# A change to a kernel

A Trainium2 kernel in Tile for eight cores. Each change is traced through the code before it is run; then its result is given, and at the end why.

## The reference

~~~python
import numpy as np
import jax
import jax.numpy as jnp
def _softmax(x, axis=-1):
    return jax.nn.softmax(x, axis=axis)
def _gelu(x):
    return jax.nn.gelu(x, approximate=True)
def _silu(x):
    return jax.nn.silu(x)
def _sigmoid(x):
    return jax.nn.sigmoid(x)
def _layernorm(x, axis=-1, eps=1e-5):
    m = jnp.mean(x, axis=axis, keepdims=True)
    v = jnp.var(x, axis=axis, keepdims=True)
    return (x - m) / jnp.sqrt(v + eps)
def _scatter_add(tgt, idx, src, axis=0):
    return tgt.at[idx].add(src)
def _segment_sum(src, seg, n):
    return jax.ops.segment_sum(src, seg, n)
kernel_name = 'mk_conv_preact_d2_conv_nchw128_485cb5'
def setup_float32(seed: int = 0):
    np.random.seed(seed)
    _w = jnp.asarray
    def _rec_inputs():
        import jax
        import jax.numpy as jnp
        _gk = jax.random.key(0)
        x = -0.000125 + 0.9999 * jax.random.normal(jax.random.fold_in(_gk, 1), (16, 128, 128, 128), jnp.float32)
        return x
    x = _rec_inputs()
    def _L0_conv_setup():
        import jax, jax.numpy as jnp
        import numpy as np
        B, DIM, H, W = (16, 128, 128, 128)
        HID = 2 * DIM
        K = 3
        def _conv1x1(x, w, b):
            return jnp.einsum('bchw,oc->bohw', x, w) + b[None, :, None, None]
        key = jax.random.key(0)
        ks = jax.random.split(key, 10)
        s = 0.05
        return {'x': jax.random.normal(ks[0], (B, DIM, H, W), dtype=jnp.float32), 'w_in': jax.random.normal(ks[1], (HID, DIM), dtype=jnp.float32) * s, 'b_in': jax.random.normal(ks[2], (HID,), dtype=jnp.float32) * s, 'kg_w1': jax.random.normal(ks[3], (HID, HID), dtype=jnp.float32) * s, 'kg_b1': jax.random.normal(ks[4], (HID,), dtype=jnp.float32) * s, 'kg_w2': jax.random.normal(ks[5], (HID * K * K, HID), dtype=jnp.float32) * s, 'kg_b2': jax.random.normal(ks[6], (HID * K * K,), dtype=jnp.float32) * s, 'w_out': jax.random.normal(ks[7], (DIM, HID), dtype=jnp.float32) * s, 'b_out': jax.random.normal(ks[8], (DIM,), dtype=jnp.float32) * s}
    _L0_conv_all = _L0_conv_setup()
    _L0_conv_in = {k: v for k, v in _L0_conv_all.items() if k in ('w_in', 'b_in', 'kg_w1', 'kg_b1', 'kg_w2', 'kg_b2', 'w_out', 'b_out', )}
    del _L0_conv_all
    def _L1_conv_setup():
        import jax, jax.numpy as jnp
        import numpy as np
        B, C, H, W = (4, 128, 256, 256)
        key = jax.random.key(0)
        k = jax.random.split(key, 6)
        x = jax.random.normal(k[0], (B, C, H, W), dtype=jnp.float32)
        freq_mask = jax.random.uniform(k[1], (1, C, 1, 1), dtype=jnp.float32)
        amp_w = jax.random.normal(k[2], (C, C), dtype=jnp.float32) * 0.05
        amp_b = jax.random.normal(k[3], (C,), dtype=jnp.float32) * 0.05
        phase_w = jax.random.normal(k[4], (C, C), dtype=jnp.float32) * 0.05
        phase_b = jax.random.normal(k[5], (C,), dtype=jnp.float32) * 0.05
        return {'x': x, 'freq_mask': freq_mask, 'amp_w': amp_w, 'amp_b': amp_b, 'phase_w': phase_w, 'phase_b': phase_b}
    _L1_conv_all = _L1_conv_setup()
    _L1_conv_in = {k: v for k, v in _L1_conv_all.items() if k in ('freq_mask', 'amp_w', 'amp_b', 'phase_w', 'phase_b', )}
    del _L1_conv_all
    return {
        "x": x,
        "L0_conv_w_in": _L0_conv_in["w_in"],
        "L0_conv_b_in": _L0_conv_in["b_in"],
        "L0_conv_kg_w1": _L0_conv_in["kg_w1"],
        "L0_conv_kg_b1": _L0_conv_in["kg_b1"],
        "L0_conv_kg_w2": _L0_conv_in["kg_w2"],
        "L0_conv_kg_b2": _L0_conv_in["kg_b2"],
        "L0_conv_w_out": _L0_conv_in["w_out"],
        "L0_conv_b_out": _L0_conv_in["b_out"],
        "L1_conv_freq_mask": _L1_conv_in["freq_mask"],
        "L1_conv_amp_w": _L1_conv_in["amp_w"],
        "L1_conv_amp_b": _L1_conv_in["amp_b"],
        "L1_conv_phase_w": _L1_conv_in["phase_w"],
        "L1_conv_phase_b": _L1_conv_in["phase_b"],
    }
def reference_float32(x, L0_conv_w_in, L0_conv_b_in, L0_conv_kg_w1, L0_conv_kg_b1, L0_conv_kg_w2, L0_conv_kg_b2, L0_conv_w_out, L0_conv_b_out, L1_conv_freq_mask, L1_conv_amp_w, L1_conv_amp_b, L1_conv_phase_w, L1_conv_phase_b):
    import jax
    import jax.numpy as jnp
    def _L0_conv_ref(x, w_in, b_in, kg_w1, kg_b1, kg_w2, kg_b2, w_out, b_out):
        import jax, jax.numpy as jnp
        import numpy as np
        B, DIM, H, W = (16, 128, 128, 128)
        HID = 2 * DIM
        K = 3
        def _conv1x1(x, w, b):
            return jnp.einsum('bchw,oc->bohw', x, w) + b[None, :, None, None]
        b, _, h, w = x.shape
        xh = _conv1x1(x, w_in, b_in)
        c = xh.shape[1]
        pooled = jnp.mean(xh, axis=(2, 3))
        hcx = jax.nn.relu(pooled @ kg_w1.T + kg_b1)
        kernels = (hcx @ kg_w2.T + kg_b2).reshape(b, c, K, K)
        x_r = xh.reshape(1, b * c, h, w)
        k_r = kernels.reshape(b * c, 1, K, K)
        y = jax.lax.conv_general_dilated(x_r, k_r, window_strides=(1, 1), padding=((1, 1), (1, 1)), feature_group_count=b * c, dimension_numbers=('NCHW', 'OIHW', 'NCHW'))
        y = y.reshape(b, c, h, w)
        y = y * jnp.tanh(jax.nn.softplus(y))
        return _conv1x1(y, w_out, b_out)
    def _L1_conv_ref(x, freq_mask, amp_w, amp_b, phase_w, phase_b):
        import jax, jax.numpy as jnp
        import numpy as np
        B, C, H, W = (4, 128, 256, 256)
        xf = jnp.fft.fftshift(jnp.fft.fft(x, axis=1), axes=1) * freq_mask
        amp = jnp.einsum('bchw,oc->bohw', xf.real, amp_w) + amp_b[None, :, None, None]
        ph = jnp.einsum('bchw,oc->bohw', xf.imag, phase_w) + phase_b[None, :, None, None]
        xc = jax.lax.complex(amp, ph)
        xi = jnp.fft.ifft(jnp.fft.ifftshift(xc, axes=1), axis=1)
        return jax.nn.relu(jnp.real(xi))
    def _gn(v, G=32, eps=1e-5):
        B_, C_, H_, W_ = v.shape
        g = v.reshape(B_, G, C_ // G, H_, W_)
        m = jnp.mean(g, axis=(2, 3, 4), keepdims=True)
        s = jnp.var(g, axis=(2, 3, 4), keepdims=True)
        return ((g - m) / jnp.sqrt(s + eps)).reshape(v.shape)
    def _ln_c(v, eps=1e-6):
        m = jnp.mean(v, axis=1, keepdims=True)
        s = jnp.var(v, axis=1, keepdims=True)
        return (v - m) / jnp.sqrt(s + eps)
    def _ln_t(v, eps=1e-5):
        m = jnp.mean(v, axis=-1, keepdims=True)
        s = jnp.var(v, axis=-1, keepdims=True)
        return (v - m) / jnp.sqrt(s + eps)
    def _to_tokens(v):
        B_, C_, H_, W_ = v.shape
        return v.reshape(B_, C_, H_ * W_).transpose(0, 2, 1)
    def _from_tokens(t, like):
        B_, C_, H_, W_ = like.shape
        return t.transpose(0, 2, 1).reshape(B_, C_, H_, W_)
    x = x + _L0_conv_ref(_gn(x), L0_conv_w_in, L0_conv_b_in, L0_conv_kg_w1, L0_conv_kg_b1, L0_conv_kg_w2, L0_conv_kg_b2, L0_conv_w_out, L0_conv_b_out)
    x = x + _L1_conv_ref(_gn(x), L1_conv_freq_mask, L1_conv_amp_w, L1_conv_amp_b, L1_conv_phase_w, L1_conv_phase_b)
    return x
_drawn_inputs = setup_float32
def setup_float32(seed=0):
    import zlib
    import numpy as np
    out = dict(_drawn_inputs(seed))
    spreads = {}
    factors = {'L0_conv_b_in': 3.519,
     'L0_conv_kg_w1': 3.404,
     'L0_conv_kg_b1': 2.901,
     'L1_conv_amp_b': 26.813,
     'L1_conv_phase_b': 24.029}
    for name, (base, spread) in spreads.items():
        noise = np.random.default_rng([zlib.crc32(name.encode()), seed]).standard_normal(out[name].shape)
        drawn = base * np.exp(spread * noise) if base else spread * noise
        out[name] = jnp.asarray(drawn.astype(out[name].dtype))
    for name, factor in factors.items():
        out[name] = (out[name] * factor).astype(out[name].dtype)
    return out
def setup_inputs():
    return {k: jnp.asarray(v).astype(jnp.bfloat16) for k, v in setup_float32(0).items()}
def reference(**inputs):
    out = reference_float32(**{k: v.astype(jnp.float32) for k, v in inputs.items()})
    return jax.tree.map(lambda v: v.astype(jnp.bfloat16), out)
~~~

## The kernel

This version passes the check below. Parts that the changes do not touch are left out, as marked.

~~~python
import numpy as np
from concourse import mybir, bass
from concourse.libnrt import PhysicalAddress, get_dma_mask_from_physical
from concourse.replica_groups import logical_to_physical_core_id
BF = mybir.dt.bfloat16
F32 = mybir.dt.float32
AF = mybir.ActivationFunctionType
ALU = mybir.AluOpType
AX = mybir.AxisListType
ET = mybir.EngineType
NI, C, HID, NT = 16, 128, 256, 9
RPC, W = 16, 128
PX = RPC * W
NB, NU = 2, 12
GN_EPS = 1e-5
ALL8 = [list(range(8))]
BATCHES = [(0, 2), (2, 5), (5, 10), (10, 16)]
RING = 10
def input_shard_spec():
    return {}
def _constants():
    k = np.arange(128)
# ... lines 23 to 36 left out
                def val(h, w):
                    hh, ww = 16 * r + h + dy - 1, w + dx - 1
                    return 0.0 if (0 <= hh < 128 and 0 <= ww < 128) else -1.0
# ... lines 40 to 46 left out
def kernel(tc, ins, outs):
# ... lines 48 to 56 left out
    with ExitStack() as es:
        P = lambda name, bufs, **kw: es.enter_context(tc.tile_pool(name=name, bufs=bufs, **kw))
        cp = P("const", 1)
        wk = P("work", 2)
# ... lines 61 to 65 left out
        def small(shape, dt, name, tag=None, bufs=None):
            kw = {} if bufs is None else {"bufs": bufs}
            return sm.tile(shape, dt, name=name, tag=tag or name, **kw)
        def psmall(name):
            return ps.tile([128, 512], F32, name=name, tag="ps")
        E_TOP, E_BOT = ((pid + 7) % 8) * RPC + RPC - 1, ((pid + 1) % 8) * RPC
        xt = {}
        def load_x(i, eng, halo=True):
            xt[i] = cp.tile([128, 18, W], BF, name=f"x{i}", tag="xr", bufs=RING)
            eng.dma_start(out=xt[i][:, 1:17, :], in_=x[i, :, bass.ds(pid * RPC, RPC), :])
            if halo:
                load_halo(i, eng)
        def load_halo(i, eng):
            eng.dma_start(out=xt[i][:, 0, :], in_=x[i, :, bass.ds(E_TOP, 1), :].rearrange("c h w -> c (h w)"))
            eng.dma_start(out=xt[i][:, 17, :], in_=x[i, :, bass.ds(E_BOT, 1), :].rearrange("c h w -> c (h w)"))
        def where(i):
            for bi, (a, b) in enumerate(BATCHES):
                if a <= i < b:
                    return bi, i - a
        lst = [small([128, b - a, 3], F32, f"lst{a}", tag=f"lst{a}", bufs=1) for a, b in BATCHES]
        def xflat(i):
            return xt[i][:, 1:17, :].rearrange("p h w -> p (h w)")
        def stat_sum(i):
            bi, j = where(i)
            junk = wk.tile([128, PX], BF, name=f"jk{i}", tag="e")[:] if i < 2 else xflat(i)
            nc.vector.tensor_scalar(out=junk, in0=xflat(i), scalar1=1.0, scalar2=0.0, op0=ALU.mult, op1=ALU.add, accum_out=lst[bi][:, j, 0:1])
        def stat_sq(i, k, dve=False):
            bi, j = where(i)
            v = xflat(i)[:, k * 1024:(k + 1) * 1024]
            acc_ = lst[bi][:, j, 1 + k:2 + k]
            if dve:
                junk = wk.tile([128, PX], BF, name=f"jk{i}_{k}", tag="e")
                nc.vector.scalar_tensor_tensor(out=junk[:, 0:1024], in0=v, scalar=1.0, in1=v, op0=ALU.mult, op1=ALU.mult, accum_out=acc_)
            else:
                junk = wk.tile([128, 1024], BF, name=f"ja{i}_{k}", tag="jq", bufs=1)
                nc.scalar.activation(out=junk[:], in_=v, func=AF.Square, accum_out=acc_)
        batch_ev = {}
        def batch_exchange(bi):
            a, b = BATCHES[bi]
            n = b - a
            every = small([128, 8, n, 3], F32, f"ev_b{bi}", tag="ev", bufs=1)
            with tc.collective(replica_groups=ALL8, shared_outs=[every[:]], sems=1) as cc:
                cc.remote_dma_broadcast_einops(every[:].rearrange("p r n k -> p r (n k)"), lst[bi][:].rearrange("p n k -> p (n k)"), remote_sem=cc.sems[0], repeat="R p f -> S p R f")
                cc.wait_inc(cc.sems[0], 16, acquire=[every[:]])
            batch_ev[bi] = every
        I32 = mybir.dt.int32
        def rsqrt_of_var(g0, g1, name, n):
            v = small([128, n, 1], F32, f"v_{name}", tag=f"v{n}")
            nc.vector.tensor_tensor(out=v[:], in0=g0, in1=g0, op=ALU.mult)
            nc.vector.tensor_tensor(out=v[:], in0=g1, in1=v[:], op=ALU.subtract)
            nc.vector.tensor_scalar(out=v[:], in0=v[:], scalar1=0.0, scalar2=GN_EPS, op0=ALU.max, op1=ALU.add)
            y = small([128, n, 1], F32, f"s_{name}", tag=f"s{n}")
            t = small([128, n, 1], F32, f"rt_{name}", tag=f"rt{n}")
            nc.vector.tensor_scalar(out=t[:].bitcast(I32), in0=v[:].bitcast(I32), scalar1=1, scalar2=None, op0=ALU.logical_shift_right)
            nc.vector.tensor_scalar(out=y[:].bitcast(I32), in0=t[:].bitcast(I32), scalar1=-1.0, scalar2=float(0x5F3759DF), op0=ALU.mult, op1=ALU.add)
            for _ in range(3):
                nc.vector.tensor_tensor(out=t[:], in0=y[:], in1=y[:], op=ALU.mult)
                nc.vector.scalar_tensor_tensor(out=t[:], in0=t[:], scalar=-0.5, in1=v[:], op0=ALU.mult, op1=ALU.mult)
                nc.vector.scalar_tensor_tensor(out=y[:], in0=t[:], scalar=1.5, in1=y[:], op0=ALU.add, op1=ALU.mult)
            return y
        man = es.enter_context(tc.manual_schedule(engines={ET.PE, ET.Activation, ET.DVE, ET.Pool, ET.SP}))
        load_x(0, nc.sync, halo=False)
        load_x(1, nc.sync, halo=False)
        base = cp.tile([128, 4, 128], F32, name="base")
        nc.scalar.dma_start(out=base[:], in_=base_d[:, :, :])
        win = wk.tile([128, 2, C], BF, name="win", tag="yb0")
        nc.scalar.dma_start(out=win[:], in_=ins["L0_conv_w_in"].rearrange("(h o) c -> o h c", h=2))
        w1 = wk.tile([128, 2, HID], BF, name="w1", tag="yb0")
        nc.scalar.dma_start(out=w1[:], in_=ins["L0_conv_kg_w1"].rearrange("(h o) c -> o h c", h=2))
        w2 = []
        for h in range(2):
            w2.append(wk.tile([128, NT, HID], BF, name=f"w2_{h}", tag="wt"))
            nc.gpsimd.dma_start(out=w2[h][:], in_=ins["L0_conv_kg_w2"].rearrange("(h o t) j -> o h t j", h=2, t=NT)[:, h])
        vec = cp.tile([128, 8], BF, name="vec")
        for j, (nm, n) in enumerate([("L0_conv_b_in", 2), ("L0_conv_kg_b1", 2)]):
            nc.scalar.dma_start(out=vec[:, 2 * j:2 * j + 2], in_=ins[nm].rearrange("(h p) -> p h", h=2))
        binr = cp.tile([16, HID], BF, name="binr")
        nc.gpsimd.dma_start(out=binr[:], in_=ins["L0_conv_b_in"].rearrange("(a n) -> a n", a=1).broadcast_to((16, HID)))
        def load_b2(name, eng):
            t = small([16, 2304], BF, f"b2r_{name}", tag="bk", bufs=1)
            eng.dma_start(out=t[:], in_=ins["L0_conv_kg_b2"].rearrange("(a n) -> a n", a=1).broadcast_to((16, 2304)))
            return t
        b2r0 = load_b2("b0", nc.gpsimd)
        load_halo(0, nc.sync)
        border_f = wk.tile([128, 284], F32, name="border_f", tag="x1", bufs=3)
        nc.sync.dma_start(out=border_f[:], in_=border_d[bass.ds(pid, 1), :, :].rearrange("a p f -> p (a f)"))
        mask = cp.tile([128, 2], F32, name="mask")
        nc.sync.dma_start(out=mask[:], in_=mask_d[bass.ds(pid, 1), :, :].rearrange("a p f -> p (a f)"))
        for j, nm in enumerate(["L0_conv_b_out", "L1_conv_amp_b", "L1_conv_phase_b"]):
            nc.sync.dma_start(out=vec[:, 4 + j:5 + j], in_=ins[nm].rearrange("(p a) -> p a", a=1))
        nc.sync.dma_start(out=vec[:, 7:8], in_=ins["L1_conv_freq_mask"].rearrange("a c b d -> c (a b d)"))
        wout = wk.tile([128, 2, HID], BF, name="wout", tag="x1", bufs=3)
# ... lines 158 to 160 left out
        ones = cp.tile([128, 128], BF, name="ones")
# ... lines 162 to 164 left out
        bkT = [cp.tile([128, HID], BF, name=f"bkT{j}") for j in range(3)]
        for j in range(3):
            nc.vector.memset(bkT[j][:], 0.0)
        identb = cp.tile([128, 128], BF, name="identb")
        nc.vector.tensor_copy(out=identb[:], in_=base[:, 3, :])
        def transpose_blocks(dst, blocks, name, eng):
            pt = pc.tile([128, 4, 128], BF, name=name, tag="pc")
            n = len(blocks)
            for j in range(n):
                nc.tensor.transpose(pt[:, j, :], blocks[j], identb[:])
            if eng is nc.scalar:
                nc.scalar.copy(out=dst, in_=pt[:, 0:n, :])
            else:
                nc.vector.tensor_copy(out=dst, in_=pt[:, 0:n, :])
        winT = cp.tile([128, 2, 128], BF, name="winT")
        w1T = cp.tile([128, 4, 128], BF, name="w1T")
        w2T = cp.tile([128, 36, 128], BF, name="w2T")
        woutT = cp.tile([128, 2, 128], BF, name="woutT")
# ... lines 183 to 198 left out
        vf = cp.tile([128, 8], F32, name="vf")
        nc.vector.tensor_copy(out=vf[:], in_=vec[:])
        border = cp.tile([128, 284], BF, name="border")
        nc.vector.tensor_copy(out=border[:], in_=border_f[:])
        s_all = cp.tile([128, NI], F32, name="s_all")
        kd = {bi: dp.tile([b - a, NU, HID], BF, name=f"kd{a}") for bi, (a, b) in enumerate(BATCHES) if bi}
        bkd = {bi: dp.tile([b - a, NT, HID], BF, name=f"bkd{a}") for bi, (a, b) in enumerate(BATCHES) if bi}
        bps = {}
        def hidden(bi):
# ... lines 208 to 213 left out
            red = small([128, n, 1], F32, f"red_{nm}", tag=f"red{n}")
            nc.vector.tensor_reduce(out=red[:, :, 0], in_=every[:, :, :, 0].rearrange("p r n -> p n r"), axis=AX.X, op=ALU.add)
            g = small([128, n, 3], F32, f"g_{nm}", tag=f"g{n}")
            nc.vector.tensor_reduce(out=g[:], in_=pg[:, 0:24 * n].rearrange("p (r n k) -> p n k r", r=8, k=3), axis=AX.X, op=ALU.add)
            nc.vector.tensor_tensor(out=g[:, :, 1:2], in0=g[:, :, 1:2], in1=g[:, :, 2:3], op=ALU.add)
            s = rsqrt_of_var(g[:, :, 0:1], g[:, :, 1:2], nm, n)
            zf = small([128, n, 1], F32, f"zf_{nm}", tag=f"zf{n}")
            nc.vector.scalar_tensor_tensor(out=zf[:], in0=red[:], scalar=1.0 / (8 * PX), in1=g[:, :, 0:1], op0=ALU.mult, op1=ALU.subtract)
            z = small([128, n, 1], BF, f"z_{nm}", tag=f"z{n}")
            nc.vector.tensor_tensor(out=z[:], in0=zf[:], in1=s[:], op=ALU.mult)
            yield
# ... lines 225 to 239 left out
        def shifted_bias(bi, zm):
            n = BATCHES[bi][1] - BATCHES[bi][0]
            pb = psmall(f"pb_b{bi}")
            nc.tensor.matmul(pb[0:n, 0:HID], lhsT=zm[:, :, 0], rhs=winT[:].rearrange("p h o -> p (h o)"), start=True, stop=True)
            bp = small([16, HID], BF, f"bp_b{bi}", tag="bp", bufs=1)
            nc.vector.tensor_tensor(out=bp[0:n, :], in0=pb[0:n, 0:HID], in1=binr[0:n, :], op=ALU.add)
            bps[bi] = bp
        def batch(bi):
            a, b = BATCHES[bi]
            n = b - a
            nm = f"b{bi}"
            for r in hidden(bi):
                if r is None:
                    yield
            ph, zm = r
            hcx = small([128, 2, n], BF, f"hcx_{nm}", tag=f"hcx{n}")
            for h in range(2):
                nc.vector.tensor_scalar(out=hcx[:, h, :], in0=ph[:, h * n:(h + 1) * n], scalar1=vf[:, 2 + h:3 + h], scalar2=0.0, op0=ALU.add, op1=ALU.max)
            b2r = load_b2(nm, nc.gpsimd)
            yield
            shifted_bias(bi, zm)
            yield
            ksb = small([16, NU, HID], BF, f"ksb_{nm}", tag="ksb", bufs=1)
            b2v = b2r[:].rearrange("p (o t) -> p t o", t=NT)
            for t0 in range(0, NT, 2):
                nt = min(2, NT - t0)
                pk = psmall(f"pk_{nm}_{t0}")
                for jh in range(2):
                    nc.tensor.matmul(pk[0:n, 0:nt * HID], lhsT=hcx[:, jh, :], rhs=w2v[:, jh, t0:t0 + nt], start=(jh == 0), stop=(jh == 1))
                o = t0 if t0 < 6 else t0 + 3
                nc.vector.tensor_tensor(out=ksb[0:n, o:o + nt, :], in0=pk[0:n, 0:nt * HID].rearrange("p (t o) -> p t o", t=nt), in1=b2v[0:n, t0:t0 + nt, :], op=ALU.add)
                yield
            bk = small([16, NT, HID], BF, f"bk_{nm}", tag="bk", bufs=1)
            for q, o in enumerate((0, 3, 9)):
                nc.vector.tensor_tensor(out=bk[0:n, 3 * q:3 * q + 3], in0=ksb[0:n, o:o + 3], in1=bps[bi][0:n, :].rearrange("p (a o) -> p a o", a=1).broadcast_to((n, 3, HID)), op=ALU.mult)
                yield
            nc.sync.dma_start(out=bkd[bi][:], in_=bk[0:n, :, :])
            winograd(ksb[0:n], nm)
            nc.sync.dma_start(out=kd[bi][:], in_=ksb[0:n])
            yield
        def winograd(k, nm):
            n = k.shape[0]
            e02 = small([128, 3, HID], BF, f"e02_{nm}", tag="e02", bufs=1)
            nc.vector.tensor_tensor(out=e02[0:n], in0=k[:, 0:3], in1=k[:, 9:12], op=ALU.add)
            nc.vector.tensor_tensor(out=k[:, 6:9], in0=e02[0:n], in1=k[:, 3:6], op=ALU.subtract)
            nc.vector.tensor_tensor(out=k[:, 3:6], in0=e02[0:n], in1=k[:, 3:6], op=ALU.add)
            nc.vector.tensor_scalar(out=k[:, 3:9], in0=k[:, 3:9], scalar1=0.5, scalar2=None, op0=ALU.mult)
        kbs = {}
        b2d = b2r0[0:1, :].rearrange("p (o t) -> p t o", t=NT)
        def kernel_bias(pts, k, t0, nt):
            nc.tensor.matmul(pts[k][:, 0:nt * HID], lhsT=ones[0:1, :], rhs=b2d[:, t0:t0 + nt, :], start=True, stop=False)
        def direct(i, hb, pts=None, tap_engines="vvvvv"):
            kb = kbs[i] = wk.tile([128, NU, HID], BF, name=f"kb{i}", tag="kb", bufs=1)
# ... lines 293 to 321 left out
        def load_kernels(i):
            bi, j = where(i)
            kbs[i] = wk.tile([128, NU, HID], BF, name=f"kb{i}", tag="kb", bufs=1)
            nc.gpsimd.dma_start(out=kbs[i][:], in_=kd[bi][j:j + 1].broadcast_to((128, NU, HID)))
            nc.gpsimd.dma_start(out=bkT[i % 3][0:NT, :], in_=bkd[bi][j])
        def weight_tensor(i):
            kb = kbs[i]
            ws = wk.tile([128, HID], BF, name=f"ws{i}", tag="ws")
            nc.vector.tensor_scalar(out=ws[:], in0=winT[:].rearrange("p h o -> p (h o)"), scalar1=s_all[:, i:i + 1], scalar2=None, op0=ALU.mult)
            wt = wts[i] = wk.tile([128, NU, HID], BF, name=f"wt{i}", tag="wt")
            eng = nc.vector if i < 3 else nc.gpsimd
            for sl in ((slice(0, 128), slice(128, 256)) if i == 0 else (slice(0, 256),)):
                eng.tensor_tensor(out=wt[:, :, sl], in0=kb[:, :, sl], in1=ws[:, sl].rearrange("p (a o) -> p a o", a=1).broadcast_to((128, NU, sl.stop - sl.start)), op=ALU.mult)
        def weight_bias(i):
            pbias = psmall(f"pbias{i}")
            for h in range(2):
                nc.tensor.matmul(pbias[:, h:h + 1], lhsT=bkT[i % 3][:, h * 128:(h + 1) * 128], rhs=ones[:, 0:1], start=True, stop=True)
            bias = biases[i] = small([128, 2], F32, f"bias{i}", tag="bias")
            nc.vector.tensor_copy(out=bias[:], in_=pbias[:, 0:2])
        ds = {}
        def xform_tiles(i):
            if i not in ds:
                ds[i] = (wk.tile([128, 16, W], BF, name=f"e{i}", tag="e"), wk.tile([128, 2, 8, W], BF, name=f"d{i}", tag="d"))
        def xform_e(i, half):
            xform_tiles(i)
            if half == 0:
                nc.vector.tensor_scalar(out=xt[i][:, 0, :], in0=xt[i][:, 0, :], scalar1=mask[:, 0:1], scalar2=None, op0=ALU.mult)
            else:
                nc.vector.tensor_scalar(out=xt[i][:, 17, :], in0=xt[i][:, 17, :], scalar1=mask[:, 1:2], scalar2=None, op0=ALU.mult)
            a = 8 * half
            nc.vector.tensor_tensor(out=ds[i][0][:, a:a + 8, :], in0=xt[i][:, a:a + 8, :], in1=xt[i][:, a + 2:a + 10, :], op=ALU.subtract)
        def xform_d(i, u, eng):
            xform_tiles(i)
            eng.tensor_tensor(out=ds[i][1][:, u], in0=xt[i][:, 2:17:2, :], in1=xt[i][:, 1:16:2, :], op=ALU.subtract if u else ALU.add)
        hs = {}
        pend = []
        def flush_mish():
            while pend:
                i, b, h, yb = pend.pop()
                nc.scalar.activation(out=yb[:], in_=yb[:], func=AF.Mish, bias=biases[i][:, h:h + 1], scale=1.0)
                hs[i, b, h] = yb
        def conv(i, b, h, fill=()):
            wt, (de, d12) = wts[i], ds[i]
            rows = {0: de[:, 8 * b:8 * b + 8:2, :], 3: de[:, 8 * b + 1:8 * b + 8:2, :], 1: d12[:, 0, 4 * b:4 * b + 4, :], 2: d12[:, 1, 4 * b:4 * b + 4, :]}
            hsl = slice(h * 128, (h + 1) * 128)
            yb = wk.tile([128, 8, W], BF, name=f"yb{i}_{b}_{h}", tag=f"yb{h}")
            bkt = bkT[i % 3][:, hsl]
            m = {}
            for n, u in enumerate((1, 2, 0, 3)):
                pt = pc.tile([128, 4, W], F32, name=f"pc{i}_{b}_{h}_{u}", tag="pc")
                last = 2 if u in (1, 2) else None
                for k, dx in enumerate((1, 0, 2)):
                    lo, hi = max(0, 1 - dx), W - max(0, dx - 1)
                    nc.tensor.matmul(pt[:, :, lo:hi], lhsT=wt[:, u * 3 + dx, hsl], rhs=rows[u][:, :, lo + dx - 1:hi + dx - 1], start=(k == 0), stop=(k == last))
                if u in (1, 2):
                    m[u] = wk.tile([128, 4, W], BF, name=f"m{i}_{b}_{h}_{u}", tag=f"m{u}")
                    nc.scalar.copy(out=m[u][:], in_=pt[:])
                else:
                    par = 0 if u == 0 else 1
                    if u == 0 and b == 0:
                        nc.tensor.matmul(pt[:, 0, 1:W - 1], lhsT=bkt, rhs=border[:, 32:158], start=False, stop=False)
                    if u == 3 and b == NB - 1:
                        nc.tensor.matmul(pt[:, 3, 1:W - 1], lhsT=bkt, rhs=border[:, 158:284], start=False, stop=False)
                    nc.tensor.matmul(pt[:, :, 0:W:W - 1], lhsT=bkt, rhs=border[:, b * 16 + par * 8:b * 16 + par * 8 + 8].rearrange("p (a b) -> p a b", a=4), start=False, stop=True)
                    if u == 0:
                        nc.vector.tensor_tensor(out=yb[:, 0:8:2, :], in0=pt[:], in1=sd[u][:], op=ALU.add)
                    else:
                        nc.vector.tensor_tensor(out=yb[:, 1:8:2, :], in0=sd[u][:], in1=pt[:], op=ALU.subtract)
                if u == 2:
                    flush_mish()
                    sd = {0: wk.tile([128, 4, W], BF, name=f"s{i}_{b}_{h}", tag="s"), 3: wk.tile([128, 4, W], BF, name=f"t{i}_{b}_{h}", tag="t")}
                    nc.vector.tensor_tensor(out=sd[0][:], in0=m[1][:], in1=m[2][:], op=ALU.add)
                    nc.vector.tensor_tensor(out=sd[3][:], in0=m[1][:], in1=m[2][:], op=ALU.subtract)
                for f in fill[n]:
                    f()
            pend.append((i, b, h, yb))
        x1s, acc = {}, {}
        def outproj(i, b, j):
            if b == 0 and j == 0:
                x1s[i] = wk.tile([128, PX], BF, name=f"x1_{i}", tag="x1", bufs=3)
                acc[i] = small([128, 2, 4], F32, f"acc{i}", tag="acc", bufs=4)
            q = 2 * b + j
            pt = po.tile([128, 512], F32, name=f"po{i}_{q}", tag="po")
            for h in range(2):
                nc.tensor.matmul(pt[:], lhsT=woutT[:, h, :], rhs=hs[i, b, h][:].rearrange("p a b -> p (a b)")[:, j * 512:(j + 1) * 512], start=(h == 0), stop=(h == 1))
            x1 = x1s[i][:, q * 512:(q + 1) * 512]
            nc.vector.scalar_tensor_tensor(out=x1, in0=pt[:], scalar=vf[:, 4:5], in1=xt[i][:, 1 + 4 * q:5 + 4 * q, :].rearrange("p a b -> p (a b)"), op0=ALU.add, op1=ALU.add, accum_out=acc[i][:, 0, q:q + 1])
            junk = wk.tile([128, 512], BF, name=f"jq{i}_{q}", tag="jq", bufs=1)
            nc.scalar.activation(out=junk[:], in_=x1, func=AF.Square, accum_out=acc[i][:, 1, q:q + 1])
        evs = {}
        class Exchange:
            def __init__(self, i, j):
                self.i, self.j = i, j
                self.every = None if i is None else small([128, 8, 2, 4], F32, f"evg{i}", tag="evg", bufs=3)
                self.rv = None if j is None else [wk.tile([128, 7, PX // 2], BF, name=f"rv{j}_{b}", tag="recv", bufs=4) for b in range(NB)]
                self.np = 4 if j == NI - 1 else 2
                shared = [t[:] for t in (self.every, *(self.rv or ())) if t is not None]
                self.cm = tc.collective(replica_groups=ALL8, shared_outs=shared, sems=1 + self.np)
                self.cc = self.cm.__enter__()
            def send(self, y):
                cc, rv, j, n = self.cc, self.rv, self.j, self.np
                w = PX // n
                piece = lambda b: rv[b * w // (PX // 2)][:, :, b * w % (PX // 2):b * w % (PX // 2) + w]
                for arm in tc.SwitchCoreId([ET.Pool, ET.SP], n=128):
                    r = arm.logical % 8
                    if r == 0:
                        cc.wait_entry_barrier(synchronizes=[t[:] for t in rv])
                        nc.sync.dma_start(out=out[j, :, 0:RPC, :].rearrange("c h w -> c (h w)"), in_=y[:])
                        for b in range(n):
                            cc.wait_inc(cc.sems[1 + b], 7 * 8, acquire=[piece(b)])
                            o = out[j, :, RPC:128, :].rearrange("c (r h) w -> c r (h w)", r=7)[:, :, b * w:(b + 1) * w]
                            nc.sync.dma_start(out=o, in_=piece(b))
                    else:
                        tgt = logical_to_physical_core_id(arm.logical - r, arm.pa.node_id)
                        pa = PhysicalAddress.from_phys(tgt, node_id=arm.pa.node_id)
                        m = get_dma_mask_from_physical(arm.pa.phys, tgt)
                        bits = [b for b in range(16) if m >> b & 1][:8]
                        for b in range(n):
                            cc.remote_dma(piece(b)[:, r - 1, :], y[:, b * w:(b + 1) * w], remote_sem=cc.sems[1 + b], pid=pa.pnc, routing_id=pa.rid, dma_engine_mask=sum(1 << b for b in bits))
            def stats(self):
                cc, i, every = self.cc, self.i, self.every
                cc.remote_dma_broadcast_einops(every[:].rearrange("p r k q -> p r (k q)"), acc[i][:].rearrange("p k q -> p (k q)"), remote_sem=cc.sems[0], repeat="R p f -> S p R f")
                cc.wait_inc(cc.sems[0], 16, acquire=[every[:]])
                evs[i] = every
            def close(self):
                self.cm.__exit__(None, None, None)
        l1 = {}
        def prep1(i):
            pg = psmall(f"pg_g{i}")
            nc.tensor.matmul(pg[:, 0:64], lhsT=base[:, 2, :], rhs=evs[i][:].rearrange("p r k q -> p (r k q)"), start=True, stop=True)
            g = small([128, 1, 2], F32, f"gg{i}", tag="gg")
            nc.vector.tensor_reduce(out=g[:, 0, :], in_=pg[:, 0:64].rearrange("p (r k q) -> p k r q", r=8, k=2), axis=AX.XY, op=ALU.add)
            s = rsqrt_of_var(g[:, :, 0:1], g[:, :, 1:2], f"g{i}", 1)
            sm_ = small([128, 1], F32, f"smn{i}", tag="smn")
            nc.vector.tensor_tensor(out=sm_[:], in0=s[:, 0, :], in1=g[:, 0, 0:1], op=ALU.mult)
            m1 = small([128, 128], BF, f"m1_{i}", tag="m1")
            nc.vector.tensor_scalar(out=m1[:], in0=mT[:], scalar1=s[:, 0, :], scalar2=None, op0=ALU.mult)
            l1[i] = (m1, sm_)
        def prep2(i):
            m1, sm_ = l1[i]
            pb = psmall(f"pb1_{i}")
            nc.tensor.matmul(pb[:, 0:1], lhsT=mT[:], rhs=sm_[:], start=True, stop=True)
            b1 = small([128, 1], F32, f"b1_{i}", tag="b1")
            nc.vector.tensor_tensor(out=b1[:], in0=c1[:], in1=pb[:, 0:1], op=ALU.subtract)
            l1[i] = (m1, b1)
        def layer1(i, q):
            m1, b1 = l1[i]
            sl = slice(q * 512, (q + 1) * 512)
            pt = po.tile([128, 512], F32, name=f"pl{i}_{q}", tag="po")
            nc.tensor.matmul(pt[:], lhsT=m1[:], rhs=x1s[i][:, sl], start=True, stop=True)
            r = wk.tile([128, 512], BF, name=f"r{i}_{q}", tag="r")
            nc.scalar.activation(out=r[:], in_=pt[:], func=AF.Relu, bias=b1[:], scale=1.0)
            nc.vector.tensor_tensor(out=x1s[i][:, sl], in0=r[:], in1=x1s[i][:, sl], op=ALU.add)
        mT = cp.tile([128, 128], F32, name="mT")
        c1 = cp.tile([128, 1], F32, name="c1")
        def static_l1():
            awpf = wk.tile([128, 4, 128], F32, name="awpf", tag="x1", bufs=3)
            nc.vector.tensor_copy(out=awpf[:, 0:2, :], in_=wout[:, 1, :].rearrange("p (a n) -> p a n", a=2))
            t1 = awpf[:, 2:4, :]
            transpose_blocks(woutT[:], [wout[:, 0, h * 128:(h + 1) * 128] for h in range(2)], "twout", nc.vector)
            yield
            pm = psmall("pm1")
            for a in range(2):
                nc.tensor.matmul(pm[:, a * 128:(a + 1) * 128], lhsT=awpf[:, a, :], rhs=base[:, a, :], start=True, stop=True)
            nc.vector.tensor_scalar(out=t1.rearrange("p a n -> p (a n)"), in0=pm[:, 0:256], scalar1=vf[:, 7:8], scalar2=1.0 / 128, op0=ALU.mult, op1=ALU.mult)
            yield
            pm = psmall("pm2")
            for a in range(2):
                nc.tensor.matmul(pm[:, 0:128], lhsT=base[:, a, :], rhs=t1[:, a, :], start=(a == 0), stop=(a == 1))
            nc.vector.tensor_copy(out=mT[:], in_=pm[:, 0:128])
            abpb = cp.tile([128, 2], F32, name="abpb")
            nc.vector.tensor_scalar(out=abpb[:, 0:1], in0=vf[:, 5:6], scalar1=1.0 / 128, scalar2=None, op0=ALU.mult)
            nc.vector.tensor_scalar(out=abpb[:, 1:2], in0=vf[:, 6:7], scalar1=-1.0 / 128, scalar2=None, op0=ALU.mult)
            yield
            pm = psmall("pm3")
            for a in range(2):
                nc.tensor.matmul(pm[:, 0:1], lhsT=base[:, a, :], rhs=abpb[:, a:a + 1], start=(a == 0), stop=(a == 1))
            nc.vector.tensor_copy(out=c1[:], in_=pm[:, 0:1])
            yield
        F = lambda f, *a: (lambda: f(*a))
# ... lines 502 to 505 left out
        pts = [pc.tile([128, 512], F32, name=f"pk0_{k}", tag="pc") for k in range(5)]
# ... lines 507 to 515 left out
        for img in range(2):
            hb.append(cp.tile([128, 2, 128], BF, name=f"hb{img}"))
# ... lines 518 to 521 left out
        for _ in range(5):
            next(d0)
        for _ in d0:
# ... lines 525 to 527 left out
        exs = {}
        def open_ex(i):
            exs[i] = Exchange(i if i < NI else None, i - 1 if i > 0 else None)
        def exchange(p):
            exs[p].stats()
            if p > 0:
                exs[p].send(x1s[p - 1])
            exs[p].close()
        from collections import defaultdict
        plan = [defaultdict(list) for _ in range(NI)]
        def put(i, s, *fs):
            if i < NI:
                plan[i][s].extend(fs)
        def put_steps(i, s, make, n):
            box = []
            def step():
                if not box:
                    box.append(make())
                next(box[0], None)
            for k in range(n):
                put(i + (s + k) // 16, (s + k) % 16, step)
            return i + (s + n) // 16, (s + n) % 16
        def put_stat(i, s, j):
            put(i, s, F(stat_sum, j), F(stat_sq, j, 0))
            put(i, s + 1, F(stat_sq, j, 1))
# ... lines 553 to 556 left out
        put_steps(0, 2, lambda: direct(1, hb[1], None, "sssss"), 10)
        put_steps(0, 6, static_l1, 4)
        put(0, 12, F(weight_tensor, 1))
        put(0, 14, F(weight_bias, 1))
        li, ls = put_steps(0, 11, lambda: batch(1), 13)
        put(1, 10, F(load_kernels, 2))
        put(1, 15, F(weight_tensor, 2), F(weight_bias, 2), F(load_kernels, 3))
        put_stat(0, 14, 5)
        put_stat(1, 2, 6)
# ... lines 566 to 568 left out
        put_steps(2, 10, lambda: batch(2), 13)
# ... lines 570 to 575 left out
        put_steps(7, 10, lambda: batch(3), 13)
        for i in range(NI):
            p = i - 1
            if 2 <= i < NI - 1:
                put(i, 0, F(weight_tensor, i + 1))
                put(i, 1, F(weight_bias, i + 1))
            if i > 1:
                for k, s in enumerate((2, 3, 6, 7)):
                    put(i, s, F(layer1, i - 2, k))
            if i > 0:
                put(i, 4, F(outproj, p, 1, 0))
                put(i, 5, F(outproj, p, 1, 1))
                put(i, 7, F(exchange, p))
            if i == 2:
                put(i, 7, F(batch_exchange, 2))
            if i == 7:
                put(i, 7, F(batch_exchange, 3))
            if i + 1 < NI:
                put(i, 7, F(xform_d, i + 1, 0, nc.gpsimd), F(xform_d, i + 1, 1, nc.gpsimd))
                put(i, 9, F(xform_e, i + 1, 0))
                put(i, 11, F(xform_e, i + 1, 1))
            put(i, 8, F(open_ex, i))
            put(i, 12, F(outproj, i, 0, 0))
            put(i, 13, F(outproj, i, 0, 1))
            if i > 0:
                put(i, 12, F(prep1, p))
                put(i, 15, F(prep2, p))
            if 1 <= i and i + 9 < NI:
                put(i, 12, F(load_x, i + 9, nc.sync))
            if 1 < i + 2 < NI and i != 0:
                if i > 1 or i + 2 > 2:
                    i > 1 and put(i, 7, F(load_kernels, i + 2))
        for i in range(NI):
            for k, (b, h) in enumerate(((0, 0), (0, 1), (1, 0), (1, 1))):
                conv(i, b, h, [plan[i][4 * k + n] for n in range(4)])
        p = NI - 1
        flush_mish()
        outproj(p, 1, 0)
        outproj(p, 1, 1)
        for q in range(4):
            layer1(p - 1, q)
        exchange(p)
        open_ex(NI)
        prep1(p)
        prep2(p)
        for q in range(4):
            layer1(p, q)
        exs[NI].send(x1s[p])
        exs[NI].close()
~~~

## The check

Each version is built for the chip and then run in the instruction-level simulator with its race detector on. The run must end, and the outputs must be finite and agree with the reference within bounds. A version can fail by a data race, a semaphore race, a deadlock, NaN or inf, wrong values, a read of memory that it has not written, or a refusal by the build. The simulator fills memory that was never written with NaN and refuses most reads of bytes that still belong to an earlier tile. Tile gives a tile its slot at its first write; tiles of one tag take their slots in the order in which the code first writes them, while other ready work may be reordered; a deadlock over slots is found when the kernel is built. The race detector takes semaphore waits and drains, with what follows from them, as order. Queue order serves between TensorE's matmuls and transposes, except in the row-tile case below; on another engine it does not order a compute instruction's write after an earlier compute instruction's read, whatever the distance. It also counts as data races, when nothing orders them, two engines on one PSUM bank and 32-partition quadrant, reads included; two matmuls from different row tiles of one tiling mode into one bank and quadrant; and two Pool instructions in which different Q7 cores both read or both write the same 16 partitions, the cores being counted from each operand's start partition. A wait on an engine's compute instruction covers its earlier compute instructions. Most reads of SBUF or PSUM bytes last written under another tensor's name are refused, padding included.

## Change 1, to the kernel above

~~~diff
--- before.py
+++ after.py
@@ -109,20 +109,49 @@
                 cc.wait_inc(cc.sems[0], 16, acquire=[every[:]])
             batch_ev[bi] = every
         I32 = mybir.dt.int32
-        def rsqrt_of_var(g0, g1, name, n):
+        clock = [0]
+        due = {}
+        chains = []
+        def defer(k, f):
+            due.setdefault(clock[0] + k, []).append(f)
+        def run_slot(fs):
+            clock[0] += 1
+            for f in due.pop(clock[0], []):
+                f()
+            for f in fs:
+                f()
+        def tick():
+            while chains:
+                if next(chains[0], "end") != "end":
+                    return
+                chains.pop(0)
+        def finish_chains():
+            while chains:
+                tick()
+        def drain():
+            while due:
+                run_slot(())
+            finish_chains()
+        def rsqrt_of_var(y, g0, g1, name, n):
             v = small([128, n, 1], F32, f"v_{name}", tag=f"v{n}")
+            t = small([128, n, 1], F32, f"rt_{name}", tag=f"rt{n}")
             nc.vector.tensor_tensor(out=v[:], in0=g0, in1=g0, op=ALU.mult)
+            yield
             nc.vector.tensor_tensor(out=v[:], in0=g1, in1=v[:], op=ALU.subtract)
+            yield
             nc.vector.tensor_scalar(out=v[:], in0=v[:], scalar1=0.0, scalar2=GN_EPS, op0=ALU.max, op1=ALU.add)
-            y = small([128, n, 1], F32, f"s_{name}", tag=f"s{n}")
-            t = small([128, n, 1], F32, f"rt_{name}", tag=f"rt{n}")
+            yield
             nc.vector.tensor_scalar(out=t[:].bitcast(I32), in0=v[:].bitcast(I32), scalar1=1, scalar2=None, op0=ALU.logical_shift_right)
+            yield
             nc.vector.tensor_scalar(out=y[:].bitcast(I32), in0=t[:].bitcast(I32), scalar1=-1.0, scalar2=float(0x5F3759DF), op0=ALU.mult, op1=ALU.add)
+            yield
             for _ in range(3):
                 nc.vector.tensor_tensor(out=t[:], in0=y[:], in1=y[:], op=ALU.mult)
+                yield
                 nc.vector.scalar_tensor_tensor(out=t[:], in0=t[:], scalar=-0.5, in1=v[:], op0=ALU.mult, op1=ALU.mult)
+                yield
                 nc.vector.scalar_tensor_tensor(out=y[:], in0=t[:], scalar=1.5, in1=y[:], op0=ALU.add, op1=ALU.mult)
-            return y
+                yield
         man = es.enter_context(tc.manual_schedule(engines={ET.PE, ET.Activation, ET.DVE, ET.Pool, ET.SP}))
         load_x(0, nc.sync, halo=False)
         load_x(1, nc.sync, halo=False)
@@ -216,7 +245,15 @@
             g = small([128, n, 3], F32, f"g_{nm}", tag=f"g{n}")
             nc.vector.tensor_reduce(out=g[:], in_=pg[:, 0:24 * n].rearrange("p (r n k) -> p n k r", r=8, k=3), axis=AX.X, op=ALU.add)
             nc.vector.tensor_tensor(out=g[:, :, 1:2], in0=g[:, :, 1:2], in1=g[:, :, 2:3], op=ALU.add)
-            s = rsqrt_of_var(g[:, :, 0:1], g[:, :, 1:2], nm, n)
+            s = small([128, n, 1], F32, f"s_{nm}", tag=f"s{n}")
+            if bi == 0:
+                for _ in rsqrt_of_var(s, g[:, :, 0:1], g[:, :, 1:2], nm, n):
+                    pass
+            else:
+                chains.append(rsqrt_of_var(s, g[:, :, 0:1], g[:, :, 1:2], nm, n))
+                for _ in range(6):
+                    yield
+                finish_chains()
             zf = small([128, n, 1], F32, f"zf_{nm}", tag=f"zf{n}")
             nc.vector.scalar_tensor_tensor(out=zf[:], in0=red[:], scalar=1.0 / (8 * PX), in1=g[:, :, 0:1], op0=ALU.mult, op1=ALU.subtract)
             z = small([128, n, 1], BF, f"z_{nm}", tag=f"z{n}")
@@ -329,7 +366,7 @@
             ws = wk.tile([128, HID], BF, name=f"ws{i}", tag="ws")
             nc.vector.tensor_scalar(out=ws[:], in0=winT[:].rearrange("p h o -> p (h o)"), scalar1=s_all[:, i:i + 1], scalar2=None, op0=ALU.mult)
             wt = wts[i] = wk.tile([128, NU, HID], BF, name=f"wt{i}", tag="wt")
-            eng = nc.vector if i < 3 else nc.gpsimd
+            eng = nc.vector if i in (0, 1, 2, 3, 5, 6, 10) else nc.gpsimd
             for sl in ((slice(0, 128), slice(128, 256)) if i == 0 else (slice(0, 256),)):
                 eng.tensor_tensor(out=wt[:, :, sl], in0=kb[:, :, sl], in1=ws[:, sl].rearrange("p (a o) -> p a o", a=1).broadcast_to((128, NU, sl.stop - sl.start)), op=ALU.mult)
         def weight_bias(i):
@@ -360,6 +397,12 @@
                 i, b, h, yb = pend.pop()
                 nc.scalar.activation(out=yb[:], in_=yb[:], func=AF.Mish, bias=biases[i][:, h:h + 1], scale=1.0)
                 hs[i, b, h] = yb
+        def output_row(yb, u, pt, sd):
+            if u == 0:
+                nc.vector.tensor_tensor(out=yb[:, 0:8:2, :], in0=pt[:], in1=sd[u][:], op=ALU.add)
+            else:
+                nc.vector.tensor_tensor(out=yb[:, 1:8:2, :], in0=sd[u][:], in1=pt[:], op=ALU.subtract)
+            tick()
         def conv(i, b, h, fill=()):
             wt, (de, d12) = wts[i], ds[i]
             rows = {0: de[:, 8 * b:8 * b + 8:2, :], 3: de[:, 8 * b + 1:8 * b + 8:2, :], 1: d12[:, 0, 4 * b:4 * b + 4, :], 2: d12[:, 1, 4 * b:4 * b + 4, :]}
@@ -383,17 +426,15 @@
                     if u == 3 and b == NB - 1:
                         nc.tensor.matmul(pt[:, 3, 1:W - 1], lhsT=bkt, rhs=border[:, 158:284], start=False, stop=False)
                     nc.tensor.matmul(pt[:, :, 0:W:W - 1], lhsT=bkt, rhs=border[:, b * 16 + par * 8:b * 16 + par * 8 + 8].rearrange("p (a b) -> p a b", a=4), start=False, stop=True)
-                    if u == 0:
-                        nc.vector.tensor_tensor(out=yb[:, 0:8:2, :], in0=pt[:], in1=sd[u][:], op=ALU.add)
-                    else:
-                        nc.vector.tensor_tensor(out=yb[:, 1:8:2, :], in0=sd[u][:], in1=pt[:], op=ALU.subtract)
-                if u == 2:
+                    defer(1, lambda u=u, pt=pt: output_row(yb, u, pt, sd))
+                if u == 0:
                     flush_mish()
                     sd = {0: wk.tile([128, 4, W], BF, name=f"s{i}_{b}_{h}", tag="s"), 3: wk.tile([128, 4, W], BF, name=f"t{i}_{b}_{h}", tag="t")}
                     nc.vector.tensor_tensor(out=sd[0][:], in0=m[1][:], in1=m[2][:], op=ALU.add)
+                    tick()
                     nc.vector.tensor_tensor(out=sd[3][:], in0=m[1][:], in1=m[2][:], op=ALU.subtract)
-                for f in fill[n]:
-                    f()
+                    tick()
+                run_slot(fill[n])
             pend.append((i, b, h, yb))
         x1s, acc = {}, {}
         def outproj(i, b, j):
@@ -405,9 +446,14 @@
             for h in range(2):
                 nc.tensor.matmul(pt[:], lhsT=woutT[:, h, :], rhs=hs[i, b, h][:].rearrange("p a b -> p (a b)")[:, j * 512:(j + 1) * 512], start=(h == 0), stop=(h == 1))
             x1 = x1s[i][:, q * 512:(q + 1) * 512]
-            nc.vector.scalar_tensor_tensor(out=x1, in0=pt[:], scalar=vf[:, 4:5], in1=xt[i][:, 1 + 4 * q:5 + 4 * q, :].rearrange("p a b -> p (a b)"), op0=ALU.add, op1=ALU.add, accum_out=acc[i][:, 0, q:q + 1])
-            junk = wk.tile([128, 512], BF, name=f"jq{i}_{q}", tag="jq", bufs=1)
-            nc.scalar.activation(out=junk[:], in_=x1, func=AF.Square, accum_out=acc[i][:, 1, q:q + 1])
+            def residual():
+                nc.vector.scalar_tensor_tensor(out=x1, in0=pt[:], scalar=vf[:, 4:5], in1=xt[i][:, 1 + 4 * q:5 + 4 * q, :].rearrange("p a b -> p (a b)"), op0=ALU.add, op1=ALU.add, accum_out=acc[i][:, 0, q:q + 1])
+                tick()
+            def square():
+                junk = wk.tile([128, 512], BF, name=f"jq{i}_{q}", tag="jq", bufs=1)
+                nc.scalar.activation(out=junk[:], in_=x1, func=AF.Square, accum_out=acc[i][:, 1, q:q + 1])
+            defer(1, residual)
+            defer(2, square)
         evs = {}
         class Exchange:
             def __init__(self, i, j):
@@ -446,32 +492,41 @@
             def close(self):
                 self.cm.__exit__(None, None, None)
         l1 = {}
-        def prep1(i):
+        def prep_chain(i):
             pg = psmall(f"pg_g{i}")
             nc.tensor.matmul(pg[:, 0:64], lhsT=base[:, 2, :], rhs=evs[i][:].rearrange("p r k q -> p (r k q)"), start=True, stop=True)
             g = small([128, 1, 2], F32, f"gg{i}", tag="gg")
             nc.vector.tensor_reduce(out=g[:, 0, :], in_=pg[:, 0:64].rearrange("p (r k q) -> p k r q", r=8, k=2), axis=AX.XY, op=ALU.add)
-            s = rsqrt_of_var(g[:, :, 0:1], g[:, :, 1:2], f"g{i}", 1)
+            s = small([128, 1, 1], F32, f"sg{i}", tag="s1")
+            yield
+            yield from rsqrt_of_var(s, g[:, :, 0:1], g[:, :, 1:2], f"g{i}", 1)
             sm_ = small([128, 1], F32, f"smn{i}", tag="smn")
             nc.vector.tensor_tensor(out=sm_[:], in0=s[:, 0, :], in1=g[:, 0, 0:1], op=ALU.mult)
+            yield
             m1 = small([128, 128], BF, f"m1_{i}", tag="m1")
             nc.vector.tensor_scalar(out=m1[:], in0=mT[:], scalar1=s[:, 0, :], scalar2=None, op0=ALU.mult)
             l1[i] = (m1, sm_)
+        def prep1(i):
+            chains.append(prep_chain(i))
         def prep2(i):
+            finish_chains()
             m1, sm_ = l1[i]
             pb = psmall(f"pb1_{i}")
             nc.tensor.matmul(pb[:, 0:1], lhsT=mT[:], rhs=sm_[:], start=True, stop=True)
             b1 = small([128, 1], F32, f"b1_{i}", tag="b1")
-            nc.vector.tensor_tensor(out=b1[:], in0=c1[:], in1=pb[:, 0:1], op=ALU.subtract)
             l1[i] = (m1, b1)
+            defer(1, lambda: nc.vector.tensor_tensor(out=b1[:], in0=c1[:], in1=pb[:, 0:1], op=ALU.subtract))
         def layer1(i, q):
             m1, b1 = l1[i]
-            sl = slice(q * 512, (q + 1) * 512)
+            x1 = x1s[i][:, q * 512:(q + 1) * 512]
             pt = po.tile([128, 512], F32, name=f"pl{i}_{q}", tag="po")
-            nc.tensor.matmul(pt[:], lhsT=m1[:], rhs=x1s[i][:, sl], start=True, stop=True)
+            nc.tensor.matmul(pt[:], lhsT=m1[:], rhs=x1, start=True, stop=True)
             r = wk.tile([128, 512], BF, name=f"r{i}_{q}", tag="r")
-            nc.scalar.activation(out=r[:], in_=pt[:], func=AF.Relu, bias=b1[:], scale=1.0)
-            nc.vector.tensor_tensor(out=x1s[i][:, sl], in0=r[:], in1=x1s[i][:, sl], op=ALU.add)
+            def add():
+                nc.vector.tensor_tensor(out=x1, in0=r[:], in1=x1, op=ALU.add)
+                tick()
+            defer(1, lambda: nc.scalar.activation(out=r[:], in_=pt[:], func=AF.Relu, bias=b1[:], scale=1.0))
+            defer(2, add)
         mT = cp.tile([128, 128], F32, name="mT")
         c1 = cp.tile([128, 1], F32, name="c1")
         def static_l1():
@@ -528,8 +583,9 @@
         exs = {}
         def open_ex(i):
             exs[i] = Exchange(i if i < NI else None, i - 1 if i > 0 else None)
-        def exchange(p):
+        def exchange_stats(p):
             exs[p].stats()
+        def exchange_send(p):
             if p > 0:
                 exs[p].send(x1s[p - 1])
             exs[p].close()
@@ -566,59 +622,74 @@
         put_stat(1, 6, 7)
         put_stat(1, 13, 8)
         put_stat(2, 2, 9)
-        put_steps(2, 10, lambda: batch(2), 13)
+        put_steps(2, 14, lambda: batch(2), 17)
+        put(3, 15, F(load_kernels, 5))
         put_stat(4, 2, 10)
         put_stat(4, 10, 11)
         put_stat(5, 2, 12)
         put_stat(5, 10, 13)
         put_stat(6, 2, 14)
         put_stat(7, 2, 15)
-        put_steps(7, 10, lambda: batch(3), 13)
+        put_steps(7, 14, lambda: batch(3), 19)
         for i in range(NI):
             p = i - 1
-            if 2 <= i < NI - 1:
-                put(i, 0, F(weight_tensor, i + 1))
-                put(i, 1, F(weight_bias, i + 1))
-            if i > 1:
-                for k, s in enumerate((2, 3, 6, 7)):
-                    put(i, s, F(layer1, i - 2, k))
             if i > 0:
                 put(i, 4, F(outproj, p, 1, 0))
                 put(i, 5, F(outproj, p, 1, 1))
-                put(i, 7, F(exchange, p))
+            if i > 1:
+                put(i, 3, F(prep2, i - 2))
+                for k, s in enumerate((6, 7, 8, 9)):
+                    put(i, s, F(layer1, i - 2, k))
+            if i > 0:
+                put(i, 8, F(exchange_stats, p))
+                put(i, 12, F(exchange_send, p))
+                put(i, 15, F(prep1, p))
             if i == 2:
-                put(i, 7, F(batch_exchange, 2))
+                put(i, 12, F(batch_exchange, 2))
             if i == 7:
-                put(i, 7, F(batch_exchange, 3))
+                put(i, 12, F(batch_exchange, 3))
             if i + 1 < NI:
-                put(i, 7, F(xform_d, i + 1, 0, nc.gpsimd), F(xform_d, i + 1, 1, nc.gpsimd))
-                put(i, 9, F(xform_e, i + 1, 0))
-                put(i, 11, F(xform_e, i + 1, 1))
-            put(i, 8, F(open_ex, i))
+                put(i, 8, F(xform_d, i + 1, 0, nc.gpsimd), F(xform_d, i + 1, 1, nc.gpsimd))
+                put(i, 10, F(xform_e, i + 1, 0))
+                put(i, 13, F(xform_e, i + 1, 1))
+            put(i, 12, F(open_ex, i))
             put(i, 12, F(outproj, i, 0, 0))
             put(i, 13, F(outproj, i, 0, 1))
-            if i > 0:
-                put(i, 12, F(prep1, p))
-                put(i, 15, F(prep2, p))
             if 1 <= i and i + 9 < NI:
-                put(i, 12, F(load_x, i + 9, nc.sync))
-            if 1 < i + 2 < NI and i != 0:
-                if i > 1 or i + 2 > 2:
-                    i > 1 and put(i, 7, F(load_kernels, i + 2))
+                put(i, 13, F(load_x, i + 9, nc.sync))
+            if i in (2, 4, 5, 9):
+                put(i, 5, F(weight_tensor, i + 1))
+                put(i, 6, F(weight_bias, i + 1))
+            elif 2 <= i < NI - 1:
+                put(i, 0, F(weight_tensor, i + 1))
+                put(i, 1, F(weight_bias, i + 1))
+            if 1 < i and i + 2 < NI and i != 3:
+                put(i, 8, F(load_kernels, i + 2))
         for i in range(NI):
             for k, (b, h) in enumerate(((0, 0), (0, 1), (1, 0), (1, 1))):
                 conv(i, b, h, [plan[i][4 * k + n] for n in range(4)])
         p = NI - 1
+        run_slot(())
+        prep2(p - 1)
         flush_mish()
         outproj(p, 1, 0)
         outproj(p, 1, 1)
+        run_slot(())
+        run_slot(())
+        exchange_stats(p)
         for q in range(4):
             layer1(p - 1, q)
-        exchange(p)
+            run_slot(())
+        drain()
+        exchange_send(p)
         open_ex(NI)
         prep1(p)
+        finish_chains()
         prep2(p)
+        drain()
         for q in range(4):
             layer1(p, q)
+            run_slot(())
+        drain()
         exs[NI].send(x1s[p])
         exs[NI].close()
~~~

### Trace

1. The diff, hunk by hunk:
 - Adds `clock`, `due`, `chains`, `defer`, `run_slot`, `tick`, `finish_chains`, `drain`. `rsqrt_of_var` becomes a generator writing a caller's `y` (tags v, rt, s).
 - `hidden`: for `bi != 0` the rsqrt goes into `chains`, six `yield`s are added, then `finish_chains()`.
 - `weight_tensor`: images 3, 5, 6, 10 move to VectorE.
 - `conv`: the output rows go through `defer`; `flush_mish` and the sums into tags s and t move from u == 2 to u == 0.
 - `outproj`: the residual (reads PSUM tag po) and the square (tag jq) are deferred.
 - `prep1`/`prep2`/`layer1`: prep is chained; bias, relu and add are deferred.
 - `exchange` is split into stats and send.
 - The plan: slots move. `batch(2)` has 17 steps from (2,14), `batch(3)` has 19 from (7,14), and `load_kernels(5)` sits at (3,15). The tail gets drains.

2. Slot arithmetic. `run_slot` increments `clock[0]` before `due.pop`. A `defer(1, ...)` made by `conv` before `run_slot(fill[n])` therefore runs inside that same slot. One made by a fill function runs at the start of the next slot.

3. Does the deferred `output_row` see a defined `sd`? At n = 2 (u = 0) the lambda is queued, `sd = {0: ..., 3: ...}` is then bound in the same call, and `run_slot` executes it. At n = 3 it runs at once as well. `u` and `pt` are bound as defaults, and `yb` and `sd` belong to that call. `pend.append` follows both rows, so the next `flush_mish` sees a fully written yb.

4. Is Mish done before `outproj`? Image i, conv k = 1 enters `pend` after slot 7 and is flushed in slot 10; `outproj(i, 0, 0)` is in slot 12. Conv k = 3 is flushed in slot 2 of the next image and read from slot 4. Tag yb0 has two slots: yb(i,1,0), first written in slot 10, follows the last read of yb(i-1,1,0) in slot 5. Tag yb1's (i,0,1) is written in slot 6, also after slot 5. The order is kept.

5. Statistics and send. For i = 5: `outproj(4,1,1)` slot 5, residual slot 6, square slot 7, `exchange_stats(4)` slot 8. `layer1(3,3)` slot 9, relu 10, add 11, `exchange_send(4)` in slot 12 sends x1s[3]. Within slot 12 the puts run send and close, then any batch exchange 2 or 3, then `open_ex(i)`, so those contexts do not nest.

6. Prep. `prep1(4)` is queued at (5,15). `prep2(4)` at (6,3) calls `finish_chains()`, so `l1[4]` exists. The bias subtraction is in slot 4, and the first relu of `layer1(4)` is in slot 7. In the tail, `prep1(p); finish_chains(); prep2(p); drain()` gives the same order.

7. Ring xr. `load_x(i + 9)` in slot 13 takes the slot of image i-1, whose last read is the residual in slot 6 of image i. Tag kb (one slot): `load_kernels(4)` at (2,8) follows `weight_tensor(3)` at (2,5); `load_kernels(5)` at (3,15) follows `weight_tensor(4)` at (3,0) and precedes `weight_tensor(5)` at (4,5). Both hold.

8. Does each batch generator still get enough calls? `step` makes one `next(box[0], None)` per planned slot. `batch` passes on every None from `hidden` as a yield. Let H be those Nones. Afterwards come one yield after `load_b2`, one after `shifted_bias`, five in `for t0 in range(0, NT, 2)`, three in the bk loop and the last one, which stands after both stores. So the call that issues `nc.sync.dma_start(out=kd[bi][:], in_=ksb[0:n])` is number H + 11.

9. Before the change, H is at least 1 from the printed `yield` after z. Lines 225-239 of `hidden` are left out; H = 2 fits the old count of 13 exactly, since 2 + 11 = 13, and more than 2 would not have fitted. After the change, `for _ in range(6): yield` gives H of at least 7, so at least 18 calls are needed, and 19 with H = 2.

10. The counts now supplied: `batch(3)` has 19, enough. `batch(2)` has 17, at least one short: with H = 7, call 17 ends after the third bk multiply, before both stores. `batch(1)` is unchanged at `put_steps(0, 11, lambda: batch(1), 13)`, and its bi is 1, so it takes the `else` branch with the six yields.

11. `batch(1)` by hand, from (0,11) to (1,7). With H = 8, call 9 does hcx and `load_b2`, call 10 `shifted_bias`, and calls 11 to 13 the first three pk groups. With H = 7 call 13 does the fourth. Neither reaches bk, `winograd` or the two stores. Does anything else drive it? The generator lives in `box` inside that `put_steps` call, and the statements printed after it only plan stats and the other batches. `drain` and `finish_chains` drive `due` and `chains`, which do not hold it. The stores to kd[1] and bkd[1] are never emitted.

12. The reader: `put(1, 10, F(load_kernels, 2))`. `where(2)` gives (1, 0), so `nc.gpsimd.dma_start(out=kbs[i][:], in_=kd[bi][j:j + 1].broadcast_to(...))` reads row 0 of `kd2`, and the next line reads `bkd2`. Both DRAM tiles belong to dp and have no other printed writer. The read is of memory that nothing has written. Images 3 and 4 read the same tile, and images 5 to 9 meet the same fault through `batch(2)`.

13. VectorE work for `weight_tensor(3)` is the same bf16 SBUF multiply that images 0 to 2 already used there, so the operands are legal. It would only carry on the bad kernel values.

14. Weighing: the moved conv, residual, prep and exchange work keeps its order. The call count fails on every schedule, independently of the left-out part of `hidden`, because one printed yield plus six already needs 18 calls against 13. The first meeting is the load of image 2's kernels from the unwritten DRAM tile. The forecast is a read of memory never written; NaN reaching an output would be the alternative if that read were let through.

Verdict before the run: it reads memory that it has not written, or goes out of bounds (chance of passing: 4 in 100).

### Result

The version produced NaN or inf.

~~~text
concourse.bass_interp.WorkerFailure: Worker process crashed during simulation: 3 (exit code 1), 8 (exit code 1)
Worker 3 raised bass_rust.NonfiniteError: kd2_279 has 393216 nan elements, 100%
(The other workers' errors are in this exception's `raised`, and on stderr.)
~~~

## Trying a fix

Steps 11 and 12 found it: `kd2_279` is `kd[1]`, and 393216 is 128 x 12 x 256, image 2's broadcast row. `batch(1)` must fit 13 calls. Step 10's shortage needs 19 calls; `batch(3)`'s 19 end at (9,0), after `load_kernels(10)` at (8,8), so that reader must move too.

~~~diff
--- before.py
+++ after.py
@@ -247,5 +247,5 @@
             nc.vector.tensor_tensor(out=g[:, :, 1:2], in0=g[:, :, 1:2], in1=g[:, :, 2:3], op=ALU.add)
             s = small([128, n, 1], F32, f"s_{nm}", tag=f"s{n}")
-            if bi == 0:
+            if bi < 2:
                 for _ in rsqrt_of_var(s, g[:, :, 0:1], g[:, :, 1:2], nm, n):
                     pass
@@ -623,6 +623,6 @@
         put_stat(1, 13, 8)
         put_stat(2, 2, 9)
-        put_steps(2, 14, lambda: batch(2), 17)
-        put(3, 15, F(load_kernels, 5))
+        put_steps(2, 14, lambda: batch(2), 19)
+        put(4, 0, F(load_kernels, 5))
         put_stat(4, 2, 10)
         put_stat(4, 10, 11)
@@ -632,4 +632,5 @@
         put_stat(7, 2, 15)
         put_steps(7, 14, lambda: batch(3), 19)
+        put(9, 0, F(load_kernels, 10))
         for i in range(NI):
             p = i - 1
@@ -664,5 +665,5 @@
                 put(i, 0, F(weight_tensor, i + 1))
                 put(i, 1, F(weight_bias, i + 1))
-            if 1 < i and i + 2 < NI and i != 3:
+            if 1 < i and i + 2 < NI and i not in (3, 8):
                 put(i, 8, F(load_kernels, i + 2))
         for i in range(NI):
~~~

`batch(1)` again needs its old 13 calls. Batches 2 and 3 store by (4,0) and (9,0), and the loads of images 5 and 10 follow in the same slots, before their `weight_tensor` at slot 5. Tag kb stays in order: images 4 and 9 are read earlier, images 6 and 11 are loaded at slot 8. The risks are a third yield in the left-out part of `hidden`, which the old 13 calls make unlikely, and a race fault in the deferred work that the NaN hid. Chance of passing: 77 in 100.

The patched version passed the check.

The pass confirms the four edits together; no hunk ran alone, and the patched version was not run on a chip. The patch cures the fault, giving up the spread chain for `batch(1)` alone. "`batch(1)` must fit 13 calls" is too strong: more calls with an earlier start or a later load would also serve. "needs 19 calls" assumed H = 2 from left-out lines; without that, 18 is the bound.

## Why change 1 failed

The call of a step-driven generator that emits a store must come, in the order in which the slots and the steps within a slot run, before the first load of that buffer; the rule comes from the printed generator code. Before the change `batch(1)`'s 13 calls ended at (1,7), ahead of the load at (1,10). The NaN fill is the check's. On a chip, not run, the harm would be real: the loads would bring in whatever DRAM held, and `weight_tensor` would multiply it into the weights, since the stores are absent from the program.

The trace in hindsight. The cause was right; the message reports it as NaN in the tile read, neither the refused read of the verdict nor the NaN in an output that step 14 gave as the alternative. Steps 8, 11 and 12 decided it. Step 10 stops short at "`batch(3)` has 19, enough": the calls suffice only for emission. From (7,14), call 18, the earliest that can store, falls at (8,15), while `load_kernels(10)` sits at (8,8), so kd[3] would be read before its store. No run showed that fault by itself; the patched version loads at (9,0), after the last generator call. The shortage of `batch(2)` in step 10 was real. H = 2 in step 9 rested on left-out lines, but the bound of 18 did not. Step 11 is too narrow in saying that the statements printed after it "only plan stats and the other batches": loads, weights and the work of each image are planned there too, but none of them drives the generator.

To carry over. When yields are added to a generator driven by a fixed number of planned steps, recount for every driver the call that issues each store, then compare its slot with the slot of the first load of that buffer; if both fall in one slot, the order of the puts decides.
